# A change to a kernel

A Trainium2 kernel in raw Bass. Each change is traced through the code before it is run; then its result is given, and at the end why.

## The reference

~~~python
import numpy as np
import jax
import jax.numpy as jnp
def _softmax(x, axis=-1):
    return jax.nn.softmax(x, axis=axis)
def _gelu(x):
    return jax.nn.gelu(x, approximate=True)
def _silu(x):
    return jax.nn.silu(x)
def _sigmoid(x):
    return jax.nn.sigmoid(x)
def _layernorm(x, axis=-1, eps=1e-05):
    m = jnp.mean(x, axis=axis, keepdims=True)
    v = jnp.var(x, axis=axis, keepdims=True)
    return (x - m) / jnp.sqrt(v + eps)
def _scatter_add(tgt, idx, src, axis=0):
    return tgt.at[idx].add(src)
def _segment_sum(src, seg, n):
    return jax.ops.segment_sum(src, seg, n)
kernel_name = 'mk_adaln_d1_jaxref_r2_3463e7'
def setup_inputs(seed: int=0):
    np.random.seed(seed)
    _w = jnp.asarray
    def _L0_attn_setup():
        import jax, jax.numpy as jnp
        import numpy as np
        D_MODEL = 512
        N_HEAD = 16
        SEG = 128
        HEAD_DIM = D_MODEL // N_HEAD
        SCALE = 1.0 / HEAD_DIM ** 0.5
        key = jax.random.key(seed)
        ks = jax.random.split(key, 9)
        B, L, D = (4, 2048, D_MODEL)
        s = 1.0 / np.sqrt(D)
        x = jax.random.normal(ks[0], (B, L, D), dtype=jnp.float32)
        Wq = jax.random.uniform(ks[1], (D, D), jnp.float32, -s, s)
        bq = jax.random.uniform(ks[2], (D,), jnp.float32, -s, s)
        Wk = jax.random.uniform(ks[3], (D, D), jnp.float32, -s, s)
        bk = jax.random.uniform(ks[4], (D,), jnp.float32, -s, s)
        Wv = jax.random.uniform(ks[5], (D, D), jnp.float32, -s, s)
        bv = jax.random.uniform(ks[6], (D,), jnp.float32, -s, s)
        Wo = jax.random.uniform(ks[7], (D, D), jnp.float32, -s, s)
        bo = jax.random.uniform(ks[8], (D,), jnp.float32, -s, s)
        return {'x': x, 'Wq': Wq, 'bq': bq, 'Wk': Wk, 'bk': bk, 'Wv': Wv, 'bv': bv, 'Wo': Wo, 'bo': bo}
    _L0_attn_in = _L0_attn_setup()
    def _L0_ffn_setup():
        import jax, jax.numpy as jnp
        import numpy as np
        B, S, D, H, E = (8, 1024, 512, 2048, 16)
        key = jax.random.key(seed)
        ks = jax.random.split(key, 4)
        sd = 1.0 / np.sqrt(D).astype(np.float32)
        sh = 1.0 / np.sqrt(H).astype(np.float32)
        return {'x': jax.random.normal(ks[0], (B, S, D), jnp.float32), 'Wg': jax.random.normal(ks[1], (D, E), jnp.float32) * sd, 'bg': jnp.zeros((E,), jnp.float32), 'W1': jax.random.normal(ks[2], (E, D, H), jnp.float32) * sd, 'b1': jnp.zeros((E, H), jnp.float32), 'W2': jax.random.normal(ks[3], (E, H, D), jnp.float32) * sh, 'b2': jnp.zeros((E, D), jnp.float32)}
    _L0_ffn_in = _L0_ffn_setup()
    _L0_c = _w((lambda *s: np.random.randn(*s).astype(np.float32) * 0.05)(4, 512))
    _L0_wmod = _w((lambda *s: np.random.randn(*s).astype(np.float32) * 0.05)(512, 6 * 512) * 512 ** (-0.5))
    _d = {'L0_attn_x': _L0_attn_in['x'], 'L0_attn_Wq': _L0_attn_in['Wq'], 'L0_attn_bq': _L0_attn_in['bq'], 'L0_attn_Wk': _L0_attn_in['Wk'], 'L0_attn_bk': _L0_attn_in['bk'], 'L0_attn_Wv': _L0_attn_in['Wv'], 'L0_attn_bv': _L0_attn_in['bv'], 'L0_attn_Wo': _L0_attn_in['Wo'], 'L0_attn_bo': _L0_attn_in['bo'], 'L0_ffn_Wg': _L0_ffn_in['Wg'], 'L0_ffn_bg': _L0_ffn_in['bg'], 'L0_ffn_W1': _L0_ffn_in['W1'], 'L0_ffn_b1': _L0_ffn_in['b1'], 'L0_ffn_W2': _L0_ffn_in['W2'], 'L0_ffn_b2': _L0_ffn_in['b2'], 'L0_c': _L0_c, 'L0_wmod': _L0_wmod}
    _x0 = _d['L0_attn_x']
    _d['L0_attn_x'] = jax.random.normal(jax.random.fold_in(jax.random.key(seed), 1), (4, 2048, 512), dtype=_x0.dtype)
    del _x0
    return _d
def reference(L0_attn_x, L0_attn_Wq, L0_attn_bq, L0_attn_Wk, L0_attn_bk, L0_attn_Wv, L0_attn_bv, L0_attn_Wo, L0_attn_bo, L0_ffn_Wg, L0_ffn_bg, L0_ffn_W1, L0_ffn_b1, L0_ffn_W2, L0_ffn_b2, L0_c, L0_wmod):
    def _L0_attn_ref(x, Wq, bq, Wk, bk, Wv, bv, Wo, bo):
        import jax, jax.numpy as jnp
        import numpy as np
        D_MODEL = 512
        N_HEAD = 16
        SEG = 128
        HEAD_DIM = D_MODEL // N_HEAD
        SCALE = 1.0 / HEAD_DIM ** 0.5
        B, L, D = x.shape
        n_seg = L // SEG
        xs = x.reshape(B, n_seg, SEG, D)
        Q = jnp.einsum('bnsd,ed->bnse', xs, Wq) + bq
        K = jnp.einsum('bnsd,ed->bnse', xs, Wk) + bk
        V = jnp.einsum('bnsd,ed->bnse', xs, Wv) + bv
        scores = jnp.einsum('bnse,bnte->bnst', Q, K) * SCALE
        attn = jax.nn.softmax(scores, axis=-1)
        local = jnp.einsum('bnst,bnte->bnse', attn, V)
        summ = xs[:, :, 0, :]
        Qg = jnp.einsum('bnd,ed->bne', summ, Wq) + bq
        Kg = jnp.einsum('bnd,ed->bne', summ, Wk) + bk
        Vg = jnp.einsum('bnd,ed->bne', summ, Wv) + bv
        scores_g = jnp.einsum('bne,bme->bnm', Qg, Kg) * SCALE
        attn_g = jax.nn.softmax(scores_g, axis=-1)
        global_out = jnp.einsum('bnm,bme->bne', attn_g, Vg)
        out = local + global_out[:, :, None, :]
        out = out.reshape(B, L, D)
        return jnp.einsum('bld,ed->ble', out, Wo) + bo
    def _L0_ffn_ref(x, Wg, bg, W1, b1, W2, b2):
        import jax, jax.numpy as jnp
        import numpy as np
        B, S, D, H, E = (8, 1024, 512, 2048, 16)
        d = x.shape[-1]
        xf = x.reshape(-1, d)
        n_tok = xf.shape[0]
        n_exp = Wg.shape[1]
        cap = -(-n_tok // n_exp)
        score = jax.nn.softmax(xf @ Wg + bg, axis=-1)
        gate = jnp.max(score, axis=-1)
        idx = jnp.argmax(score, axis=-1)
        onehot = jax.nn.one_hot(idx, n_exp, dtype=jnp.int32)
        pos = jnp.sum((jnp.cumsum(onehot, axis=0) - 1) * onehot, axis=-1)
        keep = pos < cap
        safe_pos = jnp.where(keep, pos, cap - 1)
        buf = jnp.zeros((n_exp, cap, d), x.dtype).at[idx, safe_pos].add(jnp.where(keep[:, None], xf, 0.0))
        h = jax.nn.relu(jnp.einsum('ecd,edh->ech', buf, W1) + b1[:, None, :])
        y = jnp.einsum('ech,ehd->ecd', h, W2) + b2[:, None, :]
        out = y[idx, safe_pos] * gate[:, None]
        out = jnp.where(keep[:, None], out, 0.0)
        return out.reshape(x.shape)
    x = L0_attn_x
    mod = (_silu(L0_c) @ L0_wmod).reshape(L0_c.shape[0], 6, 1, -1)
    sa, ca, ga, sb, cb, gb = (mod[:, 0], mod[:, 1], mod[:, 2], mod[:, 3], mod[:, 4], mod[:, 5])
    ga = (2 * (ga >= 0) - 1) * jnp.maximum(jnp.abs(ga), 0.25)
    gb = (2 * (gb >= 0) - 1) * jnp.maximum(jnp.abs(gb), 0.25)
    h = _layernorm(x, axis=-1) * (1 + ca) + sa
    x = x + ga * _L0_attn_ref(h, L0_attn_Wq, L0_attn_bq, L0_attn_Wk, L0_attn_bk, L0_attn_Wv, L0_attn_bv, L0_attn_Wo, L0_attn_bo)
    h = _layernorm(x, axis=-1) * (1 + cb) + sb
    x = x + gb * _L0_ffn_ref(h, L0_ffn_Wg, L0_ffn_bg, L0_ffn_W1, L0_ffn_b1, L0_ffn_W2, L0_ffn_b2)
    return x
_drawn_inputs = setup_inputs
def setup_inputs(seed=0):
    import zlib
    import numpy as np
    out = dict(_drawn_inputs(seed))
    spreads = {'L0_ffn_bg': (0.0, 0.466), 'L0_ffn_b1': (0.0, 0.8), 'L0_ffn_b2': (0.0, 0.8)}
    factors = {'L0_attn_bq': 25.503, 'L0_attn_bk': 64.0, 'L0_attn_bv': 6.748, 'L0_attn_bo': 7.74}
    for name, (base, spread) in spreads.items():
        noise = np.random.default_rng([zlib.crc32(name.encode()), seed]).standard_normal(out[name].shape)
        drawn = base * np.exp(spread * noise) if base else spread * noise
        out[name] = jnp.asarray(drawn.astype(out[name].dtype))
    for name, factor in factors.items():
        out[name] = (out[name] * factor).astype(out[name].dtype)
    return out
~~~

## The kernel

This version passes the check below. Parts that the changes do not touch are left out, as marked.

~~~python
from contextlib import ExitStack
import concourse.bass as bass
from concourse import mybir
F32 = mybir.dt.float32
F32R = mybir.dt.float32r
BF16 = mybir.dt.bfloat16
I32 = mybir.dt.int32
ACT = mybir.ActivationFunctionType
ALU = mybir.AluOpType
AX_X = mybir.AxisListType.X
P = 128
GS = 4
ROWS = GS * P
# ... lines 14 to 21 left out
class Group:
    def __init__(self, half, par):
        self.half, self.par, self.n = half, par, half * 2 + par
    def plus(self, k):
        q = self.par + k
        return Group(self.half + q // 2, q % 2)
def build_block(nc, x, wq, bq, wk, bk, wv, bv, wo, bo, wg, bg, w1, b1, w2, b2, cond, wmod, out):
    NBATCH, L, D = x.shape
    T = NBATCH * L
    KC = D // P
    NG = T // ROWS
    GPB = L // ROWS
    NSEG = T // P
    E = wg.shape[1]
    H = w1.shape[2]
    CAP = -(-T // E)
# ... lines 38 to 40 left out
    assert D == 512 and ROWS == 512 and CAP == ROWS and KC == 4 and HC == 4 and NSEG == 64 and NB % 2 == 0
    x_rows = x.rearrange("b l d -> (b l) d")
    out_rows = out.rearrange("b l d -> (b l) d")
# ... lines 44 to 50 stand in the diff
    limit = nc.sbuf_usable_end
    sizes = {F32: 4, F32R: 4, BF16: 2, I32: 4}
    cursor = [base]
# ... lines 54 to 59 left out
    def keep(name, shape, dt):
        t, end = at(name, shape, dt, cursor[0])
        cursor[0] = end + (-end) % 32
        return t
    def region(kilobytes):
        start = cursor[0]
        cursor[0] += kilobytes * KB
        assert cursor[0] <= limit
        return start
    def over(start, *tensors):
        made = []
        for name, shape, dt in tensors:
            t, start = at(name, shape, dt, start)
            made.append(t)
        return made
    ident = keep("ident", [P, P], F32)
    tri = keep("tri", [P, P], BF16)
    ones = keep("ones", [P, P], BF16)
    seg_sel = keep("seg_sel", [P, GS, P], BF16)
    grows = [keep(f"grows{i}", [P, D], BF16) for i in range(2)]
    QUAD = P // KC
    wg_s = keep("wg_s", [P, KC, QUAD], F32)
    b1_col = keep("b1_col", [P, E * H // P], F32)
    tokids = keep("tokids", [P, NSEG], I32)
    eidx = keep("eidx", [P, GS, E], F32)
    bg_bc = keep("bg_bc", [P, E], F32)
    mod_col = keep("mod_col", [P, 2, KC, NBATCH], F32)
    u_col = keep("u_col", [P, KC], F32)
    bias_col = keep("bias_col", [P, 3 * KC], F32)
    qc_bc = keep("qc_bc", [P, NBATCH], F32)
    half_neg = keep("half_neg", [P, GS], F32)
    count = keep("count", [P, E], BF16)
    over_tile = keep("over_tile", [P, GS, GS - 1], F32)
    tile_ends = keep("tile_ends", [P, GS, GS - 1], F32)
    expert_rows = keep("expert_rows", [1, E + 1], I32)
    onehot = keep("onehot", [P, GS, E], BF16)
    lg, lg_d, lg_v, lg_e, lg_r = (keep(f"lg{i}", [P, GS, E], F32) for i in range(5))
    osum = keep("osum", [P, E], F32)
    per_tok = keep("per_tok", [P, 24, GS], F32)
    (LG_MX, V_MIN, RANK, OVER, SLOT_A, SLOT_B, TILE, LG_SUM, MX, MXC, NEGB, PSUMS, PREC, VE1, MN1, RS1, NR1,
     VE2, MN2, RS2, NR2, QC, QCS, QRAW) = (per_tok[:, i, :] for i in range(24))
    stats = [keep(f"stats{i}", [P, GS, 6], F32) for i in range(2)]
    mv = [keep(f"mv{i}", [P, GS, 2], F32) for i in range(2)]
    slot_i = [keep(f"slot_i{i}", [P, GS], I32) for i in range(2)]
    pay = [keep(f"pay{i}", [P, GS, 2], I32) for i in range(2)]
    sc_t = keep("sc_t", [P, KC, NBATCH], F32)
    bk_cols = keep("bk_cols", [P, KC, NBATCH], F32)
# ... lines 107 to 113 stand in the diff
    r_m, r_v, r_xa, r_ht, r_split, r_xr = (region(16) for _ in range(6))
    r_gt, r_u, r_h2, r_h2t, r_p = region(8), region(16), region(16), region(8), region(6)
    r_tab, r_raw0 = region(32), region(8)
    full = [P, KC, D]
    m_hi, m_lo = over(r_m, ("m_hi", full, F32R), ("m_lo", full, F32R))
    v_hi, v_lo = over(r_v, ("v_hi", full, F32R), ("v_lo", full, F32R))
    xa = over(r_xa, ("xa0", full, F32), ("xa1", full, F32))
    ht = over(r_ht, ("ht0", full, F32), ("ht1", full, F32))
    ht_hi, ht_lo = over(r_split, ("ht_hi", full, F32R), ("ht_lo", full, F32R))
    xr = over(r_xr, ("xr0", full, F32), ("xr1", full, F32))
    gt, = over(r_gt, ("gt", full, F32))
# ... lines 125 to 130 stand in the diff
    batch_rows = [P, NBATCH, D]
    ga_tab, cb_tab, sb_tab, vc_tab = over(r_tab, *((f"{k}_tab", batch_rows, F32) for k in ("ga", "cb", "sb", "vc")))
    wq_s, wk_s = over(r_xr, ("wq_s", full, F32), ("wk_s", full, F32))
    wv_s, wo_s = over(r_u, ("wv_s", full, F32), ("wo_s", full, F32))
    m_f = over(cursor[0], *((f"m_f{c}", [P, D], F32) for c in range(KC - 1)))
    wo_t, = over(r_h2t, ("wo_t", full, F32))
    vo_f, = over(r_raw0, ("vo_f", full, F32))
    wm_a, = over(r_xa + 8 * KB, ("wm_a", full, F32))
    wm_b, = over(r_ht + 8 * KB, ("wm_b", full, F32))
    wm_c, wm_d = over(r_xr, ("wm_c", full, F32), ("wm_d", full, F32))
    wm_s = [wm_a, wm_b, wm_d, wm_c, wm_b, wm_d]
    modr, sc_rows = over(r_h2, ("modr", [NBATCH, 7, D], F32), ("sc_rows", [NBATCH, D], F32))
    g_x, g_a, g_b = over(r_p, ("g_x", [NSEG, D], F32), ("g_a", [NSEG, D], F32), ("g_b", [NSEG, D], F32))
    b1_rows, bo_row, bqk, hg_t = over(r_tab, ("b1_rows", [P, 2, P], F32), ("bo_row", [1, D], F32),
                                      ("bqk", [NBATCH, 2, D], F32), ("hg_t", [P, KC, NSEG], F32))
    g_split, brow, u_row, gg_t = over(r_tab + 8 * KB, ("g_split", [NSEG, 3, D], BF16), ("brow", [1, D], F32),
                                      ("u_row", [1, D], F32), ("gg_t", [P, KC, NSEG], F32))
    sg, pg, pg_t, table_init, sc_tmp, bias_rows, g_c, m_f3 = over(
        r_tab + 16 * KB, ("sg", [NSEG, NSEG], F32), ("pg", [NSEG, P], F32),
        ("pg_t", [NSEG, NSEG], F32), ("table_init", [P, E * CAP // P, 2], I32),
        ("sc_tmp", [NBATCH, D], F32), ("bias_rows", [3 * KC, P], F32),
        ("g_c", [NSEG, D], F32), ("m_f3", [P, D], F32))
# ... lines 153 to 160 stand in the diff
    w2_hi[0], w2_lo[0] = over(r_split, ("w2_hi0", full, F32R), ("w2_lo0", full, F32R))
    w2_hi[1], w2_lo[1] = over(r_xr, ("w2_hi1", full, F32R), ("w2_lo1", full, F32R))
    h1_f, = over(r_ht + 8 * KB, ("h1_f", full, F32))
    xh, = over(r_gt, ("xh", full, F32))
    bt_hi, bt_lo = over(r_u, ("bt_hi", full, F32R), ("bt_lo", full, F32R))
    h1_hi, h1_lo = [None] * 2, [None] * 2
    h1_hi[0], h1_lo[0] = over(r_h2, ("h1_hi0", full, F32R), ("h1_lo0", full, F32R))
    xo, = over(r_h2t, ("xo", full, F32))
    b2_bc, table, tok_f, batch_f, gb_index = over(
        r_p, ("b2_bc", [P, D], F32), ("table", [P, E, GS, 2], I32), ("tok_f", [P, E * GS], F32),
        ("batch_f", [P, 4, E * GS], F32), ("gb_index", [P, E * GS], I32))
    h1_hi[1], h1_lo[1], gb_rows, yo = over(
        r_tab, ("h1_hi1", full, F32R), ("h1_lo1", full, F32R), ("gb_rows", full, F32),
        ("yo", full, F32))
# ... lines 175 to 177 left out
    y_bank, h_bank = banks[:4], banks[4:]
    def sem(name):
        return stack.enter_context(nc.semaphore(name))
    made = sem("made")
    ident_made = sem("ident_made")
    init_made = sem("init_made")
    wg_cleared = sem("wg_cleared")
    cond_in, bias_in, wv_in, wo_in, summ_in = (sem(f"{k}_in") for k in ("cond", "bias", "wv", "wo", "summ"))
    wqk_in = [sem(f"wqk_in{k}") for k in range(KC)]
    wm_in = [sem(f"wm_in{i}") for i in range(6)]
    wg_in, bg_in, bo_in, bqk_in, b1_in = (sem(f"{k}_in") for k in ("wg", "bg", "bo", "bqk", "b1"))
    pro_full, pro_evac = sem("pro_full"), sem("pro_evac")
# ... lines 190 to 209 left out
    pt_full, pt_hi_done, pt_split, av_full, av_taken = (sem(k) for k in (
        "pt_full", "pt_hi_done", "pt_split", "av_full", "av_taken"))
    x2_ready, ln2_step, ln2_ready, ln2_rstd, xn2_done, h2_scaled, h2_ready = (sem(k) for k in (
# ... lines 213 to 227 stand in the diff
        "w1_hi_done", "w1_split", "w2_hi_done", "w2_split"))
    rows_cleared, xo_in, b2_in = sem("rows_cleared"), sem("xo_in"), sem("b2_in")
    xh_in = [sem(f"xh_in{j}") for j in range(GS)]
    bt_full, bt_hi_done, bt_split = sem("bt_full"), sem("bt_hi_done"), sem("bt_split")
# ... lines 232 to 234 left out
    sp_passed, pe_passed, act_passed, dve_passed, pool_passed = (sem(f"{k}_passed") for k in (
        "sp", "pe", "act", "dve", "pool"))
    def wait_past(eng, s, n):
        if not isinstance(n, int) or n > 0:
            eng.wait_ge(s, n)
    def stand_alone(eng, passed):
        eng.sem_inc(passed, 1)
# ... lines 242 to 250 left out
     PRO_END) = (0, 4, 5, 6, 7, 8, 11, 15, 16, 21, 22, 23, 25, 26, 27, 28, 30, 31, 33)
    MODS = (9, 10, 20, 24, 29, 32)
    def pro_bank(q):
        return banks[q % 8 if q < MODS[GA] else 4 + q % 4]
    LAST_POOL_SEG = GS - 1
    POOL_MADE = 9
    DVE_MADE = 8
    def results_done(eng, e, b):
        if b == 0:
            wait_past(eng, g2_done, (NB - 1) * e)
        elif b == 1:
            wait_past(eng, y_full, GS * e)
        else:
# ... lines 264 to 266 left out
    def _(sp):
        def w_rows(w):
            return w.rearrange("(c p) n -> p c n", p=P)
        def group_rows(rows, g):
            return rows[bass.ds(g.n * ROWS, ROWS), :].rearrange("(s p) d -> p s d", p=P)
        def load_x(g):
            sp.dma_start(xa[g.par][:], group_rows(x_rows, g)).then_inc(x_in[g.par], 16)
# ... lines 274 to 280 left out
        def load_wmod(m):
            sp.dma_start(wm_s[m][:], wmod[:, m * D:(m + 1) * D].rearrange("(c p) n -> p c n", p=P)) \
# ... lines 283 to 285 left out
        for i, b in enumerate((bq, bk)):
            sp.dma_start(bqk[:, i, :], b.rearrange("(a d) -> a d", a=1).to_broadcast([NBATCH, D])).then_inc(bqk_in, 16)
# ... lines 288 to 290 left out
        sp.dma_start(bo_row[:], bo.rearrange("(a d) -> a d", a=1)).then_inc(bo_in, 16)
        sp.dma_start(bg_bc[:], bg.rearrange("(a d) -> a d", a=1).to_broadcast([P, E])).then_inc(bg_in, 16)
        sp.dma_start(b1_rows[:], b1.rearrange("e (c p) -> (e c) p", p=P).rearrange("(t r) p -> r t p", r=P)) \
            .then_inc(b1_in, 16)
        sp.wait_ge(wg_cleared, 1)
        sp.dma_start(wg_s[:, :, 0:E], wg.rearrange("(c p) e -> p c e", p=P)).then_inc(wg_in, 16)
        sp.wait_ge(init_made, 2)
        sp.dma_start(table_dram.rearrange("(p a) c -> p a c", p=P), table_init[:]).then_inc(table_cleared, 16)
        sp.wait_ge(pro_full, UROW + 1)
        load_wmod(GA)
        sp.wait_ge(pro_full, V4 + 1)
        load_wmod(SB)
        sp.wait_ge(pro_full, MODS[SA] + 1)
        load_x(Group(0, 1))
        sp.wait_ge(pro_full, MODS[CA] + 1)
        load_wmod(CB)
        sp.wait_ge(mod_fixed, 1)
        sp.dma_start(mod_dram[:, VC, :], modr[:, VC, :]).then_inc(vc_stored, 16)
        sp.dma_start(qc_dram, q_const[0:NBATCH, 0:1]).then_inc(vc_stored, 16)
        sp.wait_ge(vc_stored, 32)
        def spread(row, n):
            return mod_dram[:, row, :].unsqueeze(0).to_broadcast([n, NBATCH, D])
        for b in range(NBATCH):
            seg = slice(b * (NSEG // NBATCH), (b + 1) * (NSEG // NBATCH))
            sp.dma_start(g_b[seg, :], mod_dram[b:b + 1, VC, :].to_broadcast([NSEG // NBATCH, D])).then_inc(vcg_in, 16)
            sp.dma_start(q_const_g[seg, :], qc_dram[b:b + 1, :].to_broadcast([NSEG // NBATCH, 1])).then_inc(qcg_in, 16)
        sp.dma_start(vc_tab[:], spread(VC, P)).then_inc(tab_in, 16)
        sp.dma_start(qc_bc[:], qc_dram.rearrange("b a -> a b").to_broadcast([P, NBATCH])).then_inc(qc_in, 16)
# ... lines 319 to 326 left out
        sp.dma_start(ga_tab[:], spread(GA, P)).then_inc(late_tab_in, 16)
        sp.wait_ge(g_stored, 16)
# ... lines 329 to 335 stand in the diff
                load_x(i.plus(2))
            if cur:
                wait_past(sp, av_full, 4 * i.n - 4)
                sp.dma_start(grows[i.par][0:3 * GS, :], global_dram[bass.ds(i.n * 3 * GS, 3 * GS), :]) \
                    .then_inc(grows_in[i.par], 16)
                if not isinstance(i.n, int) or i.n >= 2:
                    sp.wait_ge(xn2_done, 4 * i.n - 4)
                    stand_alone(sp, sp_passed)
                    sp.wait_ge(x2_stored[i.par], 16 * i.half)
                sp.dma_start(xr[i.par][:], group_rows(x_rows, i)).then_inc(xr_in[i.par], 16)
            if prev:
# ... lines 347 to 361 stand in the diff
            sp.dma_start(raw[2 * par + 1][:], w2_block(n)).then_inc(w2_in[par], 16)
        w1_flat = w1.rearrange("e d h -> (e d) h")
        w2_flat = w2.rearrange("e h d -> (e h) d")
        def w1_block(n):
            e, b = n
            return w1_flat[bass.ds(e * D, D), b * HB:(b + 1) * HB].rearrange("(c p) h -> p c h", p=P)
        def w2_block(n):
            e, b = n
            return w2_flat[bass.ds(e * H + b * HB, HB), :].rearrange("(c p) d -> p c d", p=P)
        sp.wait_ge(s_full, NG)
        sp.wait_ge(qc_raw, 4 * NG)
# ... lines 373 to 381 stand in the diff
        sp.dma_start(b2_bc[:], b2[0:1, :].to_broadcast([P, D])).then_inc(b2_in, 16)
        def expert(e, first, last):
            for b in range(NB):
                n = e * NB + b
                ahead = (e, b + 2) if b + 2 < NB else (e + 1, b + 2 - NB)
                if not (last and b + 2 >= NB):
                    sp.wait_ge(w1_split, n + 1)
# ... lines 389 to 394 stand in the diff
                    sp.dma_start(b2_bc[:], b2[bass.ds(e, 1), :].to_broadcast([P, D])).then_inc(b2_in, 16)
        expert(0, True, False)
        with sp.Fori(1, E - 1) as e:
            expert(e, False, False)
        expert(E - 1, False, True)
        for par in range(2):
            sp.wait_ge(x2_stored[par], 16 * (NG // 2))
# ... lines 402 to 404 left out
    def _(pe):
# ... lines 406 to 553 left out
        def iteration(i, cur, prev, prev2, nxt, prev3):
# ... lines 555 to 560 left out
            if prev2:
                pe.wait_ge(h2_ready, 4 * p2.n + 4)
                if not cur:
                    pe.wait_ge(u_split, 4 * NG)
# ... lines 565 to 585 left out
            if prev:
                pe.wait_ge(u_split, 4 * p1.n + 4)
                pe.wait_ge(pt_split, p1.n + 1)
                pe.wait_ge(grows_in[p1.par], 16 * (p1.half + 1))
# ... lines 590 to 647 left out
        def filled_tiles(rows, tile, passed_over=lambda: None, between=lambda: None):
# ... lines 649 to 658 left out
        def gathered_transpose(e, rows):
            wait_past(pe, relu_done, 4 * NB * e)
            def tile(j):
                pe.wait_ge(xh_in[j], 16 * (e + 1))
                for k in range(KC):
                    last = pe.transpose(h_bank[k][:, chunk(j)], xh[:, j, chunk(k)], ident[:])
                    if j == 0:
                        last.then_inc(bt_full, 1)
# ... lines 667 to 691 left out
        def results(e, b, rows, between=lambda: None):
# ... lines 693 to 710 left out
        def first_expert():
            rows = rows_of(0)
# ... lines 713 to 718 left out
        def expert(e):
            rows = rows_of(e)
# ... lines 721 to 736 left out
        pe.wait_ge(pos_full, NG)
        pe.wait_ge(route, RT * NG)
# ... lines 739 to 746 left out
    def _(act):
# ... lines 748 to 884 left out
        def w2_high(n, e, b):
            act.wait_ge(w2_in[b % 2], 16 * (NB // 2 * e + b // 2 + 1))
            results_done(act, e, b)
            act.activation(w2_hi[b % 2][:], raw[2 * (b % 2) + 1][:], ACT.Copy).then_inc(w2_hi_done, 1)
        def relu(e, b, j):
# ... lines 890 to 894 left out
            stand_alone(act, act_passed)
            bias = b1_col[:, bass.ds(e * (H // P) + b * HC + j, 1)]
            act.activation(h1_hi[b % 2][:, j, :], h_bank[j][:, :], ACT.Relu, bias=bias)
            act.activation(h1_f[:, j, :], h_bank[j][:, :], ACT.Relu, bias=bias).then_inc(relu_done, 1)
        def gate_rows(e):
            act.wait_ge(gate_ready, e + 1)
            act.wait_ge(gb_in, 16 * GS * (e + 1))
            for j in range(GS):
                act.activation(gb_rows[:, j, :], gb_rows[:, j, :], ACT.Copy, scale=gate_x[:, j:j + 1]) \
                    .then_inc(gb_gated, 1)
        def rows_high(e):
            for k in range(KC):
                act.wait_ge(bt_full, 4 * e + k + 1)
# ... lines 908 to 922 left out
        with act.Fori(1, E - 1) as e:
# ... lines 924 to 926 left out
    @block.vector
    def _(dve):
        dve.memset(wg_s[:], 0.0).then_inc(wg_cleared, 1)
        dve.memset(table_init[:, :, 0:1], NO_TOKEN).then_inc(init_made, 1)
        dve.memset(table_init[:, :, 1:2], 0).then_inc(init_made, 1)
        dve.memset(count[:], 0.0).then_inc(init_made, 1)
        dve.memset(grows[0][:], 0.0).then_inc(init_made, 1)
        dve.memset(grows[1][:], 0.0).then_inc(init_made, 1)
        dve.memset(pg[:], 0.0).then_inc(init_made, 1)
        dve.memset(half_neg[:], -0.5).then_inc(init_made, 1)
        dve.memset(one_row[:], 1.0).then_inc(init_made, 1)
        dve.wait_ge(init_made, DVE_MADE)
# ... lines 939 to 944 left out
        def layer_stats(g, rows, step, ready, per_step, st, mvt, ve, mn, used, parts=P, segs=GS):
            used()
            for s in range(segs):
                dve.bn_stats(st[0:parts, s, :], rows[:, s, :]).then_inc(step, 1)
            dve.wait_ge(step, per_step * g + segs)
            stand_alone(dve, dve_passed)
# ... lines 951 to 955 left out
        def stats1(g):
            dve.wait_ge(x_in[g.par], 16 * (g.half + 1))
# ... lines 958 to 968 left out
        layer_stats(0, g_x[:].unsqueeze(1), gsum_step, gsum_stats, 0, stats[1], mv[1], VE2, MN2, lambda: None, NSEG, 1)
# ... lines 970 to 1052 left out
        def route_logits(g):
# ... lines 1054 to 1058 left out
            dve.tensor_tensor(lg[:], lg[:], bg_bc[:].unsqueeze(1).to_broadcast(tok4), ALU.add).then_inc(route, 1)
# ... lines 1060 to 1062 left out
            dve.tensor_tensor(lg_d[:], lg[:], LG_MX.unsqueeze(2).to_broadcast(tok4), ALU.subtract).then_inc(route, 1)
# ... lines 1064 to 1069 left out
            dve.tensor_tensor(onehot[:], lg_v[:], V_MIN.unsqueeze(2).to_broadcast(tok4), ALU.is_equal) \
                .then_inc(route, 1)
        def route_slots(g):
# ... lines 1073 to 1080 left out
            dve.tensor_scalar(OVER, RANK, float(CAP), float(NO_TOKEN), ALU.is_ge, ALU.mult).then_inc(route, 1)
            dve.tensor_tensor(over_tile[:], RANK.unsqueeze(2).to_broadcast([P, GS, GS - 1]), tile_ends[:], ALU.is_ge) \
# ... lines 1083 to 1089 left out
            dve.scalar_tensor_tensor(out=SLOT_B, in0=V_MIN, scalar=float(CAP), in1=SLOT_A, op0=ALU.mult, op1=ALU.add) \
                .then_inc(route, 1)
            dve.wait_ge(route, r + 13)
            dve.scalar_tensor_tensor(out=SLOT_A, in0=TILE, scalar=1.0 - GS * P, in1=SLOT_B, op0=ALU.mult, op1=ALU.add) \
# ... lines 1094 to 1099 stand in the diff
            dve.tensor_tensor(count[:], count[:], osum[:], ALU.add).then_inc(route, 1)
            dve.wait_ge(route_exp, g.n + 1)
            dve.reduce_sum(LG_SUM, lg_e[:], AX_X).then_inc(route, 1)
            dve.wait_ge(route, r + 18)
            dve.reciprocal(pay[g.par][:, :, 1].bitcast(F32), LG_SUM).then_inc(route, 1)
            dve.tensor_copy(pay[g.par][:, :, 0], tokids[:, bass.ds(g.n * GS, GS)]).then_inc(route, 1)
        def iteration(i, cur, prev, prev2, nxt, prev3):
            n = i.n
            p1, p2, p3 = i.plus(-1), i.plus(-2), i.plus(-3)
            if prev:
# ... lines 1110 to 1119 left out
            if prev:
# ... lines 1121 to 1123 left out
                dve.tensor_tensor(prob[:], prob[:], PREC.unsqueeze(2).to_broadcast([P, GS, P]), ALU.mult) \
                    .then_inc(prob_ready, 1)
            if nxt:
                stats1(i.plus(1))
            if prev:
# ... lines 1129 to 1131 left out
            if prev3:
                route_slots(p3)
            if prev:
# ... lines 1135 to 1141 stand in the diff
                    dve.tensor_tensor(h2[p1.par][:, s, :], big[s][:, :],
                                      ga_tab[:, bass.ds(batch_of(p1), 1), :].rearrange("p b d -> p (b d)"), ALU.mult) \
                        .then_inc(av_taken, 1)
                    dve.wait_ge(av_taken, 4 * p1.n + s + 1)
                    dve.tensor_tensor(xr[p1.par][:, s, :], xr[p1.par][:, s, :], h2[p1.par][:, s, :], ALU.add) \
# ... lines 1147 to 1150 left out
            if prev and not cur:
                for s in range(LAST_POOL_SEG):
                    rows = h2[p1.par][:, s, :]
                    dve.wait_ge(xn2_done, 4 * p1.n + s + 1)
                    dve.tensor_tensor(rows, rows, cb_tab[:, batch_of(p1), :], ALU.mult).then_inc(last_scaled, 1)
                    dve.wait_ge(last_scaled, s + 1)
                    dve.tensor_tensor(rows, rows, sb_tab[:, batch_of(p1), :], ALU.add).then_inc(h2_ready, 1)
            if cur:
# ... lines 1159 to 1164 left out
            if nxt:
                split_rows(i.plus(1))
        def split_w1(n, e, b):
            dve.wait_ge(w1_in[b % 2], 16 * (NB // 2 * e + b // 2 + 1))
            wait_past(dve, h1_full, 4 * n - 4)
            dve.tensor_copy(w1_hi[b % 2][:], raw[2 * (b % 2)][:]).then_inc(w1_hi_done, 1)
            dve.wait_ge(w1_hi_done, n + 1)
            dve.tensor_tensor(w1_lo[b % 2][:], raw[2 * (b % 2)][:], w1_hi[b % 2][:].bitcast(F32), ALU.subtract) \
# ... lines 1173 to 1184 left out
        iteration(Group(NG // 2, 0), False, True, True, False, True)
        iteration(Group(NG // 2, 1), False, False, True, False, True)
        iteration(Group(NG // 2 + 1, 0), False, False, False, False, True)
        def w2_low(n, b):
            dve.wait_ge(w2_hi_done, n + 1)
            dve.tensor_tensor(w2_lo[b % 2][:], raw[2 * (b % 2) + 1][:], w2_hi[b % 2][:].bitcast(F32), ALU.subtract) \
# ... lines 1191 to 1198 left out
        def rows_low(e):
            for k in range(KC):
                dve.wait_ge(bt_hi_done, 4 * e + k + 1)
                dve.tensor_tensor(bt_lo[:, k, :], h_bank[k][:, :], bt_hi[:, k, :].bitcast(F32), ALU.subtract) \
                    .then_inc(bt_split, 1)
        def result_rows(e, finish=False):
            if finish:
                dve.wait_ge(gb_gated, 4 * e + GS)
                dve.wait_ge(xo_in, 16 * GS * (e + 1))
            for i in range(GS):
# ... lines 1209 to 1214 left out
                if finish:
                    dve.wait_ge(y_taken, q + 1)
                    dve.tensor_tensor(yo[:, j, :], yo[:, j, :], gb_rows[:, j, :], ALU.mult).then_inc(y_scaled, 1)
                    dve.wait_ge(y_scaled, q + 1)
# ... lines 1219 to 1229 stand in the diff
        for b in range(2, NBATCH + 1):
            dve.wait_ge(index_step, b)
            dve.scalar_tensor_tensor(out=batch_f[:, b - 1, :], in0=tok_f[:], scalar=float(L * b),
                                     in1=batch_f[:, b - 2, :], op0=ALU.is_ge, op1=ALU.add).then_inc(index_step, 1)
        dve.wait_ge(index_step, NBATCH + 1)
# ... lines 1235 to 1251 stand in the diff
                elif not last:
                    split_w1(n + 1, e + 1, 0)
                for j in range(1, HC):
# ... lines 1255 to 1258 left out
                if b == 2:
                    if not first:
                        for j in range(GS):
                            dve.wait_ge(y_sent[j], 16 * e)
                        dve.wait_ge(gb_gated, 4 * e)
                        stand_alone(dve, dve_passed)
                    dve.tensor_copy(tok_x[:], tok[:, bass.ds(GS * e, GS), 0]).then_inc(tok_x_ready, 1)
                    dve.tensor_copy(tok_g[:], gb_index[:, bass.ds(GS * e, GS)]).then_inc(tok_x_ready, 1)
                    dve.tensor_copy(gate_x[:], tok[:, bass.ds(GS * e, GS), 1].bitcast(F32)).then_inc(gate_ready, 1)
            if not last:
                rows_low(e + 1)
        expert(0, True, False)
        expert(1, False, False)
        with dve.Fori(2, E - 1) as e:
# ... lines 1273 to 1276 left out
    def _(pool):
# ... lines 1278 to 1298 left out
        pool.wait_ge(init_made, DVE_MADE)
# ... lines 1300 to 1305 left out
        def normalise1(g):
            inverse_root(g.n, ln1_ready, ln1_rstd, VE1, MN1, RS1, NR1)
            pool.wait_ge(ln1_rstd, 2 * g.n + 2)
            stand_alone(pool, pool_passed)
# ... lines 1310 to 1320 left out
        pool.wait_ge(gsum_masked, 1)
        pool.affine_select(out=blocks, in_=blocks, compare_op=ALU.is_ge, fill=FAR_BELOW, base=NSEG // NBATCH - 1,
# ... lines 1323 to 1330 stand in the diff
                                        oob_is_err=False).then_inc(scattered[g.par], 16)
        def iteration(i, prev, nxt, prev3):
            p1 = i.plus(-1)
            b = batch_of(p1)
            if nxt:
                normalise1(i.plus(1))
            if prev3:
                scatter(i.plus(-3))
            if prev:
                inverse_root(p1.n, ln2_ready, ln2_rstd, VE2, MN2, RS2, NR2)
                if isinstance(i.n, int) and i.n == 1:
                    pool.wait_ge(late_tab_in, 48)
                last_group = isinstance(p1.n, int) and p1.n == NG - 1
                first_seg = LAST_POOL_SEG if last_group else 0
                for s in range(first_seg, GS):
                    rows = h2[p1.par][:, s, :]
                    pool.wait_ge(xn2_done, 4 * p1.n + s + 1)
                    stand_alone(pool, pool_passed)
                    pool.tensor_tensor(rows, rows, cb_tab[:, bass.ds(b, 1), :].rearrange("p b d -> p (b d)"), ALU.mult) \
                        .then_inc(h2_scaled, 1)
                    pool.wait_ge(h2_scaled, 4 * p1.n + s + 1 - first_seg)
                    stand_alone(pool, pool_passed)
                    pool.tensor_tensor(rows, rows, sb_tab[:, bass.ds(b, 1), :].rearrange("p b d -> p (b d)"), ALU.add) \
                        .then_inc(h2_ready, 1)
# ... lines 1355 to 1358 left out
        with pool.Fori(2, NG // 2 - 1) as half:
            for par in range(2):
                iteration(Group(half, par), True, True, True)
        iteration(Group(NG // 2 - 1, 0), True, True, True)
        iteration(Group(NG // 2 - 1, 1), True, False, True)
        iteration(Group(NG // 2, 0), True, False, True)
        iteration(Group(NG // 2, 1), False, False, True)
        iteration(Group(NG // 2 + 1, 0), False, False, True)
        def gather(rows, source, tokens, done, n=T):
            for j in range(GS - 1, -1, -1):
# ... lines 1369 to 1379 stand in the diff
            stand_alone(pool, pool_passed)
            gather(gb_rows, mod_dram.rearrange("b r d -> (b r) d"), tok_g, gb_in, NBATCH * 7)
            gather(xo, out_rows, tok_x, xo_in)
        def finish_rows(e):
            pool.wait_ge(xo_in, 16 * GS * (e + 1))
            for i in range(GS):
                q, j = 4 * e + i, GS - 1 - i
                if not (isinstance(e, int) and e == E - 1):
                    pool.wait_ge(gb_gated, 4 * e + j + 1)
# ... lines 1389 to 1393 left out
                stand_alone(pool, pool_passed)
                pool.indirect_dma_start(out=out_rows, out_offset=bass.IndirectOffsetOnAxis(tok_x[:, j:j + 1], 0),
# ... lines 1396 to 1410 stand in the diff
        gather_x(E - 1)
        finish_rows(E - 1)
# ... lines 1413 to 1416 left out
def kernel(**inputs):
# ... lines 1418 to 1423 left out
    for name in _INS:
        a = _np.ascontiguousarray(inputs[name])
        arrays[f"in_{name}_dram"] = a
        args.append(nc.dram_tensor(f"in_{name}_dram", a.shape, _mybir.dt.from_np(a.dtype), kind="ExternalInput").ap())
    shape = inputs["L0_attn_x"].shape
    out = nc.dram_tensor("out_0_dram", shape, _mybir.dt.float32, kind="ExternalOutput").ap()
# ... lines 1430 to 1432 left out
~~~

## The check

Each version is built for the chip and then run in the instruction-level simulator with its race detector on. The run must end, and the outputs must be finite and agree with the reference within bounds. A version can fail by a data race, a semaphore race, a deadlock, NaN or inf, wrong values, a read of memory that it has not written, or a refusal by the build. The simulator fills memory that was never written with NaN and refuses most reads of bytes that still belong to an earlier tile. The race detector takes semaphore waits and drains, with what follows from them, as order. Queue order serves between TensorE's matmuls and transposes, except in the row-tile case below; on another engine it does not order a compute instruction's write after an earlier compute instruction's read, whatever the distance. It also counts as data races, when nothing orders them, two engines on one PSUM bank and 32-partition quadrant, reads included; two matmuls from different row tiles of one tiling mode into one bank and quadrant; and two Pool instructions in which different Q7 cores both read or both write the same 16 partitions, the cores being counted from each operand's start partition. A wait on an engine's compute instruction covers its earlier compute instructions. Most reads of SBUF or PSUM bytes last written under another tensor's name are refused, padding included.

## Change 1, to the kernel above

~~~diff
--- before.py
+++ after.py
@@ -44,7 +44,7 @@
     mod_dram = nc.dram_tensor("mod_rows", (NBATCH, 7, D), F32, kind="Internal").ap()
     qc_dram = nc.dram_tensor("query_consts", (NBATCH, 1), F32, kind="Internal").ap()
     global_dram = nc.dram_tensor("global_rows", (NSEG * 3, D), BF16, kind="Internal").ap()
-    h2_dram = nc.dram_tensor("h2_rows", (T, D), F32, kind="Internal").ap()
+    slot_dram = nc.dram_tensor("slot_rows", (E * CAP, D), F32, kind="Internal").ap()
     table_dram = nc.dram_tensor("slot_table", (E * CAP, 2), I32, kind="Internal").ap()
     KB = 1024
     base = nc.sbuf_base + (-nc.sbuf_base) % 64
@@ -107,7 +107,6 @@
     q_const = keep("q_const", [P, 4], F32)
     q_const_g = keep("q_const_g", [NSEG, 1], F32)
     one_row = keep("one_row", [1, NSEG], F32)
-    tok_h = keep("tok_h", [P, GS], I32)
     tok_x = keep("tok_x", [P, GS], I32)
     tok_g = keep("tok_g", [P, GS], I32)
     gate_x = keep("gate_x", [P, GS], F32)
@@ -125,6 +124,7 @@
     u_hi, u_lo = over(r_u, ("u_hi", full, F32R), ("u_lo", full, F32R))
     h2 = over(r_h2, ("h2_0", full, F32), ("h2_1", full, F32))
     h2t, = over(r_h2t, ("h2t", full, F32))
+    stage, = over(r_raw0, ("stage", full, F32))
     seg_sq = [P, GS, P]
     prob, pt_hi, pt_lo = over(r_p, ("prob", seg_sq, F32), ("pt_hi", seg_sq, F32R), ("pt_lo", seg_sq, F32R))
     logit_parts, = over(cursor[0], ("logit_parts", [P, ROWS], F32))
@@ -153,8 +153,8 @@
     m_f.append(m_f3)
     qc_junk = prob[:].rearrange("p s t -> p (s t)")
     QCS2 = [QC, QCS]
-    raw = over(r_raw0, ("raw0", full, F32)) + over(r_xa, ("raw1", full, F32), ("raw2", full, F32)) \
-        + over(r_ht, ("raw3", full, F32))
+    raw = over(r_xa, ("raw0", full, F32), ("raw1", full, F32)) + over(r_ht, ("raw2", full, F32)) \
+        + over(r_raw0, ("raw3", full, F32))
     w1_hi, w1_lo, w2_hi, w2_lo = [None] * 2, [None] * 2, [None] * 2, [None] * 2
     w1_hi[0], w1_lo[0] = over(r_m, ("w1_hi0", full, F32R), ("w1_lo0", full, F32R))
     w1_hi[1], w1_lo[1] = over(r_v, ("w1_hi1", full, F32R), ("w1_lo1", full, F32R))
@@ -213,15 +213,16 @@
         "x2_ready", "ln2_step", "ln2_ready", "ln2_rstd", "xn2_done", "h2_scaled", "h2_ready"))
     last_scaled = sem("last_scaled")
     x2_stored = [sem(f"x2_stored{i}") for i in range(2)]
-    h2_stored = [sem(f"h2_stored{i}") for i in range(2)]
+    h2_staged = [sem(f"h2_staged{i}") for i in range(2)]
     h2t_full, h2t_done, parts_full, parts_out, lg_full = (sem(k) for k in (
         "h2t_full", "h2t_done", "parts_full", "parts_out", "lg_full"))
     lg_step = sem("lg_step")
     route, route_exp, pos_full = (sem(k) for k in ("route", "route_exp", "pos_full"))
     scattered = [sem(f"scattered{i}") for i in range(2)]
+    rows_sent = [sem(f"rows_sent{i}") for i in range(2)]
     count_full, rows_counted = sem("count_full"), sem("rows_counted")
-    table_in, index_step, tok_h_ready, tok_x_ready, gate_ready, gb_in, gb_gated = (sem(k) for k in (
-        "table_in", "index_step", "tok_h_ready", "tok_x_ready", "gate_ready", "gb_in", "gb_gated"))
+    table_in, index_step, tok_x_ready, gate_ready, gb_in, gb_gated = (sem(k) for k in (
+        "table_in", "index_step", "tok_x_ready", "gate_ready", "gb_in", "gb_gated"))
     w1_in = [sem(f"w1_in{i}") for i in range(2)]
     w2_in = [sem(f"w2_in{i}") for i in range(2)]
     w1_hi_done, w1_split, w2_hi_done, w2_split = (sem(k) for k in (
@@ -329,7 +330,7 @@
         sp.dma_start(cb_tab[:], spread(CB, P)).then_inc(late_tab_in, 16)
         sp.wait_ge(table_cleared, 16)
         sp.dma_start(sb_tab[:], spread(SB, P)).then_inc(late_tab_in, 16)
-        def iteration(i, cur, prev, load2):
+        def iteration(i, cur, prev, prev2, load2):
             if load2:
                 sp.wait_ge(t1_full, 4 * i.n + 4)
                 sp.wait_ge(qc_raw, 4 * i.n + 4)
@@ -347,15 +348,22 @@
                 g = i.plus(-1)
                 sp.wait_ge(x2_ready, 4 * g.n + 4)
                 sp.dma_start(group_rows(out_rows, g), xr[g.par][:]).then_inc(x2_stored[g.par], 16)
+            if prev2:
+                g, before = i.plus(-2), i.plus(-3)
+                if not isinstance(i.n, int) or i.n >= 3:
+                    sp.wait_ge(rows_sent[before.par], 16 * GS * (before.half + 1))
                 sp.wait_ge(h2_ready, 4 * g.n + 4)
-                sp.dma_start(group_rows(h2_dram, g), h2[g.par][:]).then_inc(h2_stored[g.par], 16)
-        iteration(Group(0, 0), True, False, True)
-        iteration(Group(0, 1), True, True, True)
-        with sp.Fori(1, NG // 2 - 1) as half:
+                stand_alone(sp, sp_passed)
+                sp.dma_start(stage[:], h2[g.par][:]).then_inc(h2_staged[g.par], 16)
+        iteration(Group(0, 0), True, False, False, True)
+        iteration(Group(0, 1), True, True, False, True)
+        iteration(Group(1, 0), True, True, True, True)
+        iteration(Group(1, 1), True, True, True, True)
+        with sp.Fori(2, NG // 2 - 1) as half:
             for par in range(2):
-                iteration(Group(half, par), True, True, True)
+                iteration(Group(half, par), True, True, True, True)
         for n in range(NG - 2, NG):
-            iteration(Group(n // 2, n % 2), True, True, False)
+            iteration(Group(n // 2, n % 2), True, True, True, False)
         def load_w1(n, par):
             sp.dma_start(raw[2 * par][:], w1_block(n)).then_inc(w1_in[par], 16)
         def load_w2(n, par):
@@ -373,9 +381,16 @@
         load_w1((0, 0), 0)
         load_w2((0, 0), 0)
         load_w1((0, 1), 1)
+        iteration(Group(NG // 2, 0), False, True, False, False)
+        sp.wait_ge(rows_sent[1], 16 * GS * (NG // 2 - 1))
         load_w2((0, 1), 1)
-        iteration(Group(NG // 2, 0), False, True, False)
-        sp.wait_ge(h2_ready, 4 * NG)
+        def load_xh(e):
+            rows = slot_dram[bass.ds(e * CAP, CAP), :].rearrange("(p j) d -> p j d", j=GS)
+            for j in range(GS - 1, -1, -1):
+                sp.dma_start(xh[:, j, :], rows[:, j, :]).then_inc(xh_in[j], 16)
+        for par in range(2):
+            sp.wait_ge(rows_sent[par], 16 * GS * (NG // 2))
+        load_xh(0)
         for par in range(2):
             sp.wait_ge(scattered[par], 16 * GS * (NG // 2))
         sp.dma_start(table[:], table_dram.rearrange("(e p j) c -> p e j c", p=P, j=GS)).then_inc(table_in, 16)
@@ -389,6 +404,10 @@
                     load_w1(ahead, b % 2)
                     sp.wait_ge(w2_split, n + 1)
                     load_w2(ahead, b % 2)
+                if b == 0 and not last:
+                    sp.wait_ge(bt_full, 4 * e + 4)
+                    stand_alone(sp, sp_passed)
+                    load_xh(e + 1)
                 if b == 1 and not first:
                     sp.wait_ge(y_taken, 4 * e)
                     stand_alone(sp, sp_passed)
@@ -1094,6 +1113,7 @@
                 .then_inc(route, 1)
             dve.wait_ge(route, r + 14)
             wait_past(dve, scattered[g.par], 16 * GS * g.half)
+            wait_past(dve, rows_sent[g.par], 16 * GS * g.half)
             dve.tensor_scalar(slot_i[g.par][:], SLOT_A, float(E * CAP), None, ALU.add).then_inc(route, 1)
             dve.tensor_reduce(osum[:], onehot[:].rearrange("p s e -> p e s"), AX_X, ALU.add).then_inc(route, 1)
             dve.wait_ge(route, r + 16)
@@ -1135,7 +1155,7 @@
                 if isinstance(n, int) and n == 1:
                     dve.wait_ge(late_tab_in, 48)
                 if not isinstance(n, int) or n >= 3:
-                    dve.wait_ge(h2_stored[p1.par], 16 * p1.half)
+                    dve.wait_ge(h2_staged[p1.par], 16 * p1.half)
                 dve.wait_ge(xr_in[p1.par], 16 * (p1.half + 1))
                 for s in range(GS):
                     dve.wait_ge(av_full, 4 * p1.n + s + 1)
@@ -1219,11 +1239,10 @@
                     dve.tensor_tensor(yo[:, j, :], yo[:, j, :], xo[:, j, :], ALU.add).then_inc(y_ready, 1)
         dve.wait_ge(count_full, 1)
         dve.tensor_copy(expert_rows[:, 0:E], pos_bank[0:1, 0:E]).then_inc(rows_counted, 1)
-        dve.memset(xh[:], 0.0).then_inc(rows_cleared, 1)
         split_w1(0, 0, 0)
+        rows_low(0)
         dve.wait_ge(table_in, 16)
         tok = table[:].rearrange("p e j c -> p (e j) c")
-        dve.tensor_copy(tok_h[:], tok[:, 0:GS, 0]).then_inc(tok_h_ready, 1)
         dve.tensor_copy(tok_f[:], tok[:, :, 0]).then_inc(index_step, 1)
         dve.wait_ge(index_step, 1)
         dve.tensor_scalar(batch_f[:, 0, :], tok_f[:], float(L), None, ALU.is_ge).then_inc(index_step, 1)
@@ -1235,17 +1254,11 @@
         dve.tensor_scalar(gb_index[:], batch_f[:, NBATCH - 1, :], 7.0, float(GB), ALU.mult, ALU.add) \
             .then_inc(index_step, 1)
         dve.wait_ge(index_step, NBATCH + 2)
-        rows_low(0)
         dve.memset(xo[:], 0.0).then_inc(rows_cleared, 1)
         dve.memset(gb_rows[:], 0.0).then_inc(rows_cleared, 1)
         def expert(e, first, last):
             for b in range(NB):
                 n = NB * e + b
-                if b == 0 and not last:
-                    for j in range(GS):
-                        dve.wait_ge(xh_in[j], 16 * (e + 1))
-                    stand_alone(dve, dve_passed)
-                    dve.tensor_copy(tok_h[:], tok[:, bass.ds(GS * (e + 1), GS), 0]).then_inc(tok_h_ready, 1)
                 split_hidden(e, b, 0)
                 if b + 1 < NB:
                     split_w1(n + 1, e, b + 1)
@@ -1323,8 +1336,18 @@
                            pattern=[[NSEG // NBATCH, NBATCH], [0, NSEG // NBATCH]], channel_multiplier=-1) \
             .then_inc(gsum_masked, 1)
         def scatter(g):
+            late = isinstance(g.n, int) and g.n >= NG - 2
             pool.wait_ge(route, RT * g.n + RT)
+            if late:
+                pool.wait_ge(h2_ready, 4 * g.n + 4)
+            else:
+                pool.wait_ge(h2_staged[g.par], 16 * (g.half + 1))
             stand_alone(pool, pool_passed)
+            for s in range(GS):
+                rows = h2[g.par] if late else stage
+                pool.indirect_dma_start(out=slot_dram, out_offset=bass.IndirectOffsetOnAxis(slot_i[g.par][:, s:s + 1], 0),
+                                        in_=rows[:, s, :], in_offset=None, bounds_check=E * CAP - 1,
+                                        oob_is_err=False).then_inc(rows_sent[g.par], 16)
             for s in range(GS):
                 pool.indirect_dma_start(out=table_dram, out_offset=bass.IndirectOffsetOnAxis(slot_i[g.par][:, s:s + 1], 0),
                                         in_=pay[g.par][:, s, :], in_offset=None, bounds_check=E * CAP - 1,
@@ -1369,11 +1392,6 @@
                 pool.indirect_dma_start(out=rows[:, j, :], out_offset=None, in_=source,
                                         in_offset=bass.IndirectOffsetOnAxis(tokens[:, j:j + 1], 0), bounds_check=n - 1,
                                         oob_is_err=False).then_inc(done[j] if isinstance(done, list) else done, 16)
-        def gather_h(e):
-            wait_past(pool, bt_full, 4 * e)
-            pool.wait_ge(tok_h_ready, e + 1)
-            stand_alone(pool, pool_passed)
-            gather(xh, h2_dram, tok_h, xh_in)
         def gather_x(e):
             pool.wait_ge(tok_x_ready, 2 * e + 2)
             wait_past(pool, y_scaled, 4 * e)
@@ -1396,15 +1414,10 @@
                                         in_=yo[:, j, :], in_offset=None, bounds_check=T - 1, oob_is_err=False) \
                     .then_inc(y_sent[j], 16)
         for par in range(2):
-            pool.wait_ge(h2_stored[par], 16 * (NG // 2))
             pool.wait_ge(x2_stored[par], 16 * (NG // 2))
-        pool.wait_ge(rows_cleared, 1)
-        gather_h(0)
-        gather_h(1)
-        pool.wait_ge(rows_cleared, 3)
+        pool.wait_ge(rows_cleared, 2)
         gather_x(0)
         with pool.Fori(1, E - 1) as e:
-            gather_h(e + 1)
             finish_rows(e - 1)
             gather_x(e)
         finish_rows(E - 2)
~~~

### Trace

1. Hunks in order.
- `h2_dram` (T rows) becomes `slot_dram`, `(E * CAP, D)` = 8192 x 512 F32, Internal.
- `tok_h` is dropped.
- `stage` is added over `r_raw0`.
- `raw0`/`raw1` move to `r_xa`, `raw2` to `r_ht`, `raw3` to `r_raw0`.
- `h2_stored` becomes `h2_staged`; `rows_sent[2]` is added; `tok_h_ready` is removed.
- The SP `iteration` gains `prev2`: group i-2 is copied from `h2` to `stage`.
- SP gains `load_xh`, a plain DMA of slot rows into `xh`.
- DVE: a `rows_sent` wait before `slot_i`, `h2_staged` before `h2`, no memset of `xh`, no `tok_h` copies, and `rows_low(0)` earlier.
- Pool `scatter` also scatters rows into `slot_dram`; `gather_h` is removed and `rows_cleared` is awaited at 2.

2. The raw buffers. `load_w1((0,0),0)` goes to `raw0` (xa0), `load_w2((0,0),0)` to `raw1` (xa1) and `load_w1((0,1),1)` to `raw2` (first half of `r_ht`). The old code loaded the same 24 KiB of xa0, xa1 and ht0 at this place in SP's order, behind `s_full` and `qc_raw`. `raw3` now lies on `stage`. The last staged group is 13 (SP iteration 15). Its reader is scatter(13), and `sp.wait_ge(rows_sent[1], 16 * GS * (NG // 2 - 1))` is 448 = 64 * 7. Group 13 has par 1 and half 6, so 64 * (6 + 1) = 448. The overwrite is ordered.

3. Staging, first trips. SP iteration 2 stages group 0 after `h2_ready` 4, with no `rows_sent` wait. Pool iteration 3 runs scatter(0) and waits `h2_staged[0]` >= 16. SP iteration 3 waits `rows_sent[0]` >= 64 and then stages group 1. Iteration 4 waits `rows_sent[1]` >= 64 for group 1 and stages group 2. In a middle trip, i = 8, `before` = 5 (half 2, par 1), so the wait is 192, the third par-1 scatter. `stage` is not overwritten while being read.

4. Does this cycle? Scatter(i-3) in Pool iteration i needs DVE `route_slots(i-3)` of iteration i. SP loads `xr` and `grows` for i earlier in the same iteration, and x for i+1 an iteration earlier. DVE's `h2_staged[p1.par]` >= 16 * p1.half asks, at i = 3, for 16, met by group 0 in SP iteration 2. At i = 16, p1 = 15 asks for 112, the seventh par-1 staging (group 13), in SP iteration 15. That staging waits for scatter(12) in Pool iteration 15, which does not depend on DVE iteration 16. No cycle shows in the printed lines.

5. Late groups 14 and 15 scatter from `h2` directly. `h2_ready` >= 60 for 14: could DVE's three adds for group 15 stand in for a Pool add of group 14? DVE's adds wait on `xn2_done` of group 15. By the names, that follows Pool's `inverse_root` for group 15, which is issued after Pool's adds for 14; the ACT lines are left out. For 15 the wait is 64, the total of all increments. `h1_hi0` later overwrites `r_h2`. Expert 0's hidden rows need its transpose, which needs `xh_in`, issued after both `rows_sent` reach 512. The late reads are therefore complete.

6. `slot_i` reuse: DVE waits `scattered[g.par]` and now `rows_sent[g.par]` at 64 * g.half, so both scatters of the earlier same-parity group have landed. The indirect destination is DRAM, the source is an SBUF `[P, D]` row and the issuer is Pool, all legal forms. `rows_cleared` now has two increments, `xo` and `gb_rows`, and the wait is 2. The counts agree.

7. Who writes every byte of `slot_dram` before `load_xh` reads it? The only writer is the row scatter, one row per kept token at `slot_i`. `OVER` sends ranks at or above `CAP` = 512 out of bounds, where `bounds_check=E * CAP - 1, oob_is_err=False` drops them. The table has an initial fill, `dma_start(table_dram..., table_init[:])`; `slot_dram` has no such line in the diff. There are 8192 tokens and 16 * 512 = 8192 slots. Every slot is written only if each expert receives exactly 512 tokens. Routing is an argmax over random logits with a random bias `L0_ffn_bg` of spread 0.466, so experts above 512 drop tokens and others stay short.

8. What does the read take? `rows = slot_dram[bass.ds(e * CAP, CAP), :]` viewed `(p j) d -> p j d`, and all four j are loaded whole: 512 rows whatever the expert's count. Rank r lies at slot (r % 128) * 4 + r // 128, per `scalar=1.0 - GS * P`. An expert with 300 tokens leaves p >= 44 of j = 2 and all of j = 3 unwritten. The load has no count, bounds test or mask.

9. Did the old code close this? It did `dve.memset(xh[:], 0.0)` and gathered by `tok_h`, with `NO_TOKEN` skipped, so empty rows held zeros or older finite rows. Both are removed. `filled_tiles` on PE may pass over whole empty tiles (its body is left out), but the DMA still reads them, and a partly filled tile is transposed in full.

10. Would the NaN stay harmless? Through the transpose, w1 and w2 products, a NaN token could stay within its own column and its own y row, which the output scatter drops as an invalid token. Outputs might stay finite. The check nevertheless fails this read of unwritten memory.

11. Next expert: `load_xh(e + 1)` follows `bt_full` >= 4e + 4, so PE's reads are done. For a tile that PE passed over, the wait on `xh_in[j]` sits in `tile(j)`. The removed DVE block waited for all four `xh_in`. Unless `passed_over` waits, no wait on `xh_in[j]` stands between load e and load e + 1 into `xh[:, j, :]` (the Trainium skill's DMA page states that queue order does not order completion). The deciding lines are left out, so a race there stays possible only, and it comes later.

12. Weighing: the staging pipeline, semaphores and raw moves hold. The certain fault is `load_xh` reading slots that no token filled, at the latest at the first under-filled expert, before any NaN in compute. The forecast is a refused read of never-written DRAM, with NaN on the way as the nearest alternative and the `xh` race third.

Verdict before the run: it reads memory that it has not written, or goes out of bounds (chance of passing: 8 in 100).

### Result

The version produced NaN or inf.

~~~text
NonfiniteError: slot_rows has 28672 nan elements, 43.75%
~~~

## Trying a fix

Steps 7 and 8 found this: 28672 NaN elements being 43.75% makes the refused read 65536 elements, one `rows[:, j, :]` of 128 x 512, with 56 rows that no token filled. A repair must write all of `slot_dram` before the scatters. Step 11's possible overlap of two `xh` loads is closed too.

~~~diff
--- before.py
+++ after.py
@@ -221,4 +221,5 @@
     scattered = [sem(f"scattered{i}") for i in range(2)]
     rows_sent = [sem(f"rows_sent{i}") for i in range(2)]
+    slots_filled = sem("slots_filled")
     count_full, rows_counted = sem("count_full"), sem("rows_counted")
     table_in, index_step, tok_x_ready, gate_ready, gb_in, gb_gated = (sem(k) for k in (
@@ -331,4 +332,7 @@
         sp.wait_ge(table_cleared, 16)
         sp.dma_start(sb_tab[:], spread(SB, P)).then_inc(late_tab_in, 16)
+        for n in range(NG):
+            g = Group(n // 2, n % 2)
+            sp.dma_start(group_rows(slot_dram, g), group_rows(x_rows, g)).then_inc(slots_filled, 16)
         def iteration(i, cur, prev, prev2, load2):
             if load2:
@@ -358,4 +362,5 @@
         iteration(Group(0, 0), True, False, False, True)
         iteration(Group(0, 1), True, True, False, True)
+        sp.wait_ge(slots_filled, 16 * NG)
         iteration(Group(1, 0), True, True, True, True)
         iteration(Group(1, 1), True, True, True, True)
@@ -407,4 +412,6 @@
                 if b == 0 and not last:
                     sp.wait_ge(bt_full, 4 * e + 4)
+                    for j in range(GS):
+                        sp.wait_ge(xh_in[j], 16 * (e + 1))
                     stand_alone(sp, sp_passed)
                     load_xh(e + 1)
~~~

Sixteen copies of 512 finite `x_rows` rows cover all 8192 slots. SP waits for 256 before it stages group 0, and Pool's first scatter waits for that staging, so no copy lands over a scattered row. Empty slots keep finite rows whose results the output scatter drops by `NO_TOKEN`. The `xh_in` waits cannot cycle. The risks are one more semaphore and a fault in left-out lines that the NaN hid, such as an order missing on `gt`'s bytes. Chance of passing: 72 in 100.

The patched version passed the check.

The pass confirms that finite rows in every slot of `slot_dram`, ordered before the first scatter, remove the fault; the patched version was not run on a chip. Empty slots now hold `x_rows` rows, not zeros. The fill could also stand beside that of `table_dram`. The try's "must write all of `slot_dram`" is too strict: a load that skips the empty slots, into an `xh` that was zeroed first, would also read only written rows (not run). The `xh_in` waits rest on left-out lines, and they may order more than is needed.

## Why change 1 failed

The deciding rule comes from the check's terms: memory that was never written holds NaN, and a version can fail by a read of it, whether or not its values reach the output. The earlier kernel was protected by `dve.memset(xh[:], 0.0)` and by a gather that skipped `NO_TOKEN`.

On a chip the rows would hold whatever was there: finite leftovers would likely be dropped with their empty slots. Whether NaN bits would spread through the fp32 `pe.transpose` is not settled here (not run).

The trace in hindsight. Steps 7 and 8 decided it: one writer, one row per kept token, whole-tile loads. The report named `slot_rows`, the DMA's source, so it came at the read and not in compute.

Recounted: 448, 192, 112, 60, 64 and 512 hold, and so does the 300-token example (300 - 256 = 44).

Step 5 rests on left-out ACT lines. Step 10's "could stay within its own column" is a guess, which no run tests. Step 11's possible `xh` race rests on left-out lines. The patched version adds `xh_in` waits before `load_xh(e + 1)`, so its pass does not show whether that race was real. It does support the staging waits in the simulator, for the inputs run.

To carry over. When a masked gather into a zeroed tile becomes a scatter to DRAM followed by a whole-block load, compare the rows written with the rows loaded for an under-filled block. Look for an initial fill that is ordered before the first scatter, or for a load that leaves the unwritten rows out.
